# A change to a kernel

A Trainium2 kernel in raw Bass. Each change is traced through the code before it is run; then its result is given, and at the end why.

## The inputs

From the reference program:

~~~python
kernel_name = 'mk_seq_postln_d2_jaxref_r8_a2d4ea'
~~~

The reference program's inputs, by name, type and shape:

~~~text
L0_attn_x: float32 [8, 256, 256]
L0_attn_W_in: float32 [1024, 256]
L0_attn_conv_w: float32 [512, 1, 4]
L0_attn_conv_b: float32 [512]
L0_attn_W_out: float32 [256, 512]
L0_attn_W_mlp1: float32 [1024, 256]
L0_attn_W_mlp2: float32 [256, 1024]
L0_ffn_gate_w: float32 [32, 256]
L0_ffn_Wg: float32 [32, 256, 96]
L0_ffn_Wu: float32 [32, 256, 96]
L0_ffn_Wd: float32 [32, 96, 256]
L0_ffn_cWg: float32 [16, 256, 128]
L0_ffn_cWu: float32 [16, 256, 128]
L0_ffn_cWd: float32 [16, 128, 256]
L1_attn_Wq: float32 [256, 2048]
L1_attn_bq: float32 [2048]
L1_attn_Wk: float32 [256, 512]
L1_attn_bk: float32 [512]
L1_attn_Wv: float32 [256, 512]
L1_attn_bv: float32 [512]
L1_attn_Wo: float32 [2048, 256]
L1_attn_bo: float32 [256]
L1_ffn_gate_weight: float32 [16, 256]
L1_ffn_gate_up_weights: float32 [16, 352, 256]
L1_ffn_down_weights: float32 [16, 256, 176]
L1_ffn_shared_gate_up: float32 [704, 256]
L1_ffn_shared_down: float32 [256, 352]
~~~

## The kernel

This version passes the check below. Parts that the changes do not touch are left out, as marked.

~~~python
from contextlib import ExitStack
import numpy as np
import concourse.bass as bass
from concourse import mybir
ALU = mybir.AluOpType
ACT = mybir.ActivationFunctionType
AX_X = mybir.AxisListType.X
F32 = mybir.dt.float32
F32R = mybir.dt.float32r
BF16 = mybir.dt.bfloat16
U32 = mybir.dt.uint32
U16 = mybir.dt.uint16
P = 128
D = 256
DC = D // P
N_TOK = 8 * 256
SEQ = 256
BLK = 512
N_BLK = N_TOK // BLK
BPH = 2
N_HALF = N_BLK // BPH
TT = BLK // P
D_IN = 512
CT = D_IN // P
TAPS = 4
D_MLP = 4 * D
MT = D_MLP // P
# ... lines 28 to 34 left out
NE = 32
SMALL = 0.05
HEADS, DH, KV = 16, 128, 4
GRP = HEADS // KV
VP = 4
SCALE = float(1.0 / np.sqrt(np.float32(DH)))
# ... lines 41 to 43 left out
def build_program(nc, xT, w_mix, conv_wb, gw0, gw1, moe_w, sel, w_att, att_b, ident_d, outT):
    with ExitStack() as keep:
# ... lines 46 to 48 left out
        def sem(name):
            return keep.enter_context(nc.semaphore(name))
        xh = sb("xh", [P, DC, N_TOK], F32R)
        xl = sb("xl", [P, DC, N_TOK], F32R)
# ... lines 53 to 55 left out
        mean_w = sb("mean_w", [P, P])
        half_c = sb("half_c", [P, 1])
        one_c = sb("one_c", [P, 1])
        iota_f = sb("iota_f", [P, NE])
        ln_r = [sb(f"ln_r{i}", [P, DC, BLK]) for i in range(2)]
# ... lines 61 to 64 left out
        convw = sb("convw", [P, CT, TAPS + 1])
        attb = sb("attb", [P, HEADS + KV + KV + DC])
        gwr = sb("gwr", [P, 2, DC, NE])
        gwh = sb("gwh", [P, 2, DC, NE], F32R)
        gwl = sb("gwl", [P, 2, DC, NE], F32R)
# ... lines 70 to 84 left out
        W_MIX = DC * 2 * D_IN + CT * D + DC * D_MLP + MT * D
# ... lines 86 to 88 left out
        with ExitStack() as phase:
            stack.append(phase)
            mixh = sb("mixh", [P, W_MIX], F32R)
            mixl = sb("mixl", [P, W_MIX], F32R)
# ... lines 93 to 98 left out
        with ExitStack() as tables:
# ... lines 100 to 103 left out
            with ExitStack() as phase:
                stack.append(phase)
                xp = [sb(f"xp{i}", [P, 2, SEQ + TAPS - 1]) for i in range(2)]
                cacc = [sb(f"cacc{i}", [P, 2, SEQ]) for i in range(2)]
                sxc = sb("sxc", [P, BLK])
                sz = [sb(f"sz{i}", [P, BLK]) for i in range(2)]
# ... lines 110 to 149 left out
        ps = keep.enter_context(nc.psum_tensor("ps", [P, 8, BLK], F32))
        STAT = 7
        def f32(ap):
            return ap.bitcast(F32)
        def cols(b):
            return bass.ds(b * BLK, BLK)
        const_in = sem("const_in")
        const_ready = sem("const_ready")
        gwl_ready = sem("gwl_ready")
# ... lines 159 to 164 stand in the diff
        n_sum = sem("n_sum")
        n_stat = sem("n_stat")
        n_in = sem("n_in")
        n_pow = sem("n_pow")
# ... lines 169 to 176 left out
        l_xh = sem("l_xh")
        l_xl = sem("l_xl")
        pad_zero = sem("pad_zero")
        xp_mm = sem("xp_mm")
# ... lines 181 to 186 stand in the diff
        y_hi = sem("y_hi")
        y_lo = sem("y_lo")
        mix_out = sem("mix_out")
        x1_done = sem("x1_done")
# ... lines 191 to 245 left out
        R1, R2, LN = "first", "second", "layer"
        LAST = N_BLK - 1
        order = [(R1, 0), (R1, 1)]
        for b in range(N_BLK):
            order += [(LN, b - 1)] * (b >= 1) + [(R2, b)] * (b < LAST) + [(R1, b + 2)] * (b + 2 < N_BLK) + [(R2, LAST)] * (b == LAST - 1)
        order += [(LN, k) for k in range(N_BLK - 1, 4 * N_BLK)]
        rank = {norm: n for n, norm in enumerate(order)}
        r_rank = {norm: n for n, norm in enumerate(x for x in order if x[0] != LN)}
        LN_OFF = rank[(LN, N_BLK)] - N_BLK
        def ln_rank(k):
            return rank[(LN, k)] if isinstance(k, int) else k + LN_OFF
        def r_of(k):
            if not isinstance(k, int):
# ... lines 259 to 268 stand in the diff
        def att_norms(b):
            if isinstance(b, int) and b == 0:
                k = 2 * N_BLK - 2
                return {3: k, 8: k + 1}, {4: k, 11: k + 1}, {7: k, 12: k + 1}
# ... lines 273 to 278 left out
        RAWW = 1024
        N_RAW_A = W_MIX // RAWW
# ... lines 281 to 322 left out
        def first_tile(phase_d, half):
            return (N_HALF * TILES_0 + half * TILES_1) if phase_d else half * TILES_0
        block = keep.enter_context(nc.Block())
        @block.sync
# ... lines 327 to 333 stand in the diff
            x_load(a_x, 0, ax_in)
            mix_load(0)
            mix_load(1)
            sp.dma_start(ident[:], ident_d).then_inc(const_in, 16)
            sp.dma_start(convw[:], conv_wb).then_inc(const_in, 16)
            sp.dma_start(attb[:], att_b).then_inc(const_in, 16)
            sp.dma_start(gwr[:, 0], gw0).then_inc(const_in, 16)
            sp.dma_start(gwr[:, 1], gw1).then_inc(const_in, 16)
            mix_load(2)
            x_load(a_xr, 0, axr_in)
            sp.wait_ge(n_x, rank[(R1, 0)] + 1)
# ... lines 345 to 347 left out
            for b in range(1, N_BLK):
                if b + 1 < N_BLK:
                    sp.wait_ge(n_x, rank[(R1, b)] + 1)
                    x_load(a_x, b + 1, ax_in)
                if b < LAST:
                    sp.wait_ge(l_r, b)
                    x_load(a_xr, b, axr_in)
            def att_load(c):
                if not isinstance(c, int):
                    sp.wait_ge(att_lo, c)
                sp.dma_start(raw[:], w_att[:, bass.ds(c * RAWW, RAWW)]).then_inc(att_in, 16)
            def tile_loads(g, t, s, first=False):
                if not first:
                    sp.wait_ge(w_lo, g - 1)
                sp.dma_start(wraw[s][:], moe_w[t]).then_inc(w_in[s], 16)
                if not first:
                    sp.wait_ge(e_c, BPH * (g - 1))
                sp.dma_start(selt[s][:].bitcast(U16), sel[t]).then_inc(sel_in[s], 16)
            sp.wait_ge(mix_out, N_BLK)
            for half in range(N_HALF):
# ... lines 368 to 377 left out
                sp.wait_ge(e_g, 1)
# ... lines 379 to 387 left out
            sp.wait_ge(e_dn, BPH * N_HALF * TILES_0)
            for b in range(N_BLK):
                if b:
                    sp.wait_ge(v_mm, b * VP)
                sp.wait_ge(l_xl, N_BLK + b + 1)
                sp.dma_start(f32(xbh[:]), f32(xh[:, :, b * BLK:(b + 1) * BLK])).then_inc(xb_in, 16)
                sp.dma_start(f32(xbl[:]), f32(xl[:, :, b * BLK:(b + 1) * BLK])).then_inc(xb_in, 16)
            sp.wait_ge(v_mm, N_BLK * VP)
            sp.wait_ge(s_mm, N_BLK * HEADS)
# ... lines 397 to 404 left out
            for b in range(N_BLK):
                sp.wait_ge(n_x, ln_rank(3 * N_BLK + b) + 1)
                sp.dma_start(outT[:, :, b * BLK:(b + 1) * BLK], r_of(3 * N_BLK + b)[:]).then_inc(store, 16)
            sp.wait_ge(store, 16 * N_BLK)
        @block.gpsimd
        def _(pool):
            def norm_sum(n):
                pool.wait_ge(n_sq, n + 1)
                nc.gpsimd.tensor_tensor(n_sumb[:], n_sqb[:, 0], n_sqb[:, 1], ALU.add).then_inc(n_sum, 1)
            def norm_pow(n):
                pool.wait_ge(n_in, n + 1)
                nc.gpsimd.tensor_tensor(n_powb[:], n_inb[:], half_c[:].broadcast_to([P, TT]), ALU.pow).then_inc(n_pow, 1)
            def norm(n):
                norm_sum(n)
                norm_pow(n)
            def ln_sum(k):
                pool.wait_ge(l_r, k + 1)
                pool.wait_ge(n_stat, ln_rank(k))
                nc.gpsimd.tensor_tensor(n_sumb[:], r_of(k)[:, 0], r_of(k)[:, 1], ALU.add).then_inc(l_sum, 1)
            def ln(k):
                ln_sum(k)
                norm(ln_rank(k))
            def y_low(b, ct):
                pool.wait_ge(y_hi, b * CT + ct + 1)
# ... lines 429 to 439 stand in the diff
                nc.gpsimd.tensor_tensor(res(b)[:], res(b)[:], a_x1[:], ALU.add).then_inc(x01_done, 1)
                norm_pow(rank[(R2, b)])
            for b in range(LAST):
# ... lines 443 to 452 stand in the diff
                return nc.gpsimd.tensor_tensor(out, x, one_c[:].broadcast_to(list(x.shape)), ALU.mult)
            def tile_split(g, s, first=False):
                pool.wait_ge(w_in[s], 8 * (g - s) + 16)
                if not first:
# ... lines 457 to 459 left out
                nc.gpsimd.tensor_tensor(wl[s][:], wraw[s][:], f32(wh[s][:]), ALU.subtract).then_inc(w_lo, 1)
            def att_split(c):
                pool.wait_ge(att_in, 16 * c + 16)
                at = bass.ds(c * RAWW, RAWW)
                pool_round(atth[:, at], raw[:]).then_inc(att_hi, 1)
                pool.wait_ge(att_hi, c + 1)
                nc.gpsimd.tensor_tensor(attl[:, at], raw[:], f32(atth[:, at]), ALU.subtract).then_inc(att_lo, 1)
# ... lines 467 to 505 left out
        def _(act):
            def mix_split_hi(c):
                act.wait_ge(mix_in[c % 2], 16 * (c // 2 + 1))
                nc.scalar.copy(mixh[:, c * RAWW:(c + 1) * RAWW], ln_r[c % 2][:].rearrange("p a b -> p (a b)")).then_inc(mix_hi, 1)
# ... lines 510 to 513 left out
            def rms_hi(i, b):
                act.wait_ge(n_x, rank[(i, b)] + 1)
                if i == R1 and b >= 1:
                    act.wait_ge(z_mm, b * CT)
                if i == R2 and b == LAST:
                    act.wait_ge(z_mm, N_BLK * CT)
                elif i == R2 and b >= 1:
                    act.wait_ge(m1_mm, b * MT)
                nc.scalar.copy((hh[0] if i == R1 else h_of(b)[0])[:], n_sqb[:]).then_inc(r_hh, 1)
            def rms_sq(i, b):
                if i == R1:
                    act.wait_ge(ax_in, 16 * (b + 1))
                else:
                    act.wait_ge(x1_done, b + 1)
                n = rank[(i, b)]
                if n:
                    act.wait_ge(r_hl, r_rank[(i, b)])
                norm_sq(n, a_x if i == R1 else a_x1)
            def ln_sq(k):
                act.wait_ge(l_xc, k + 1)
                norm_sq(ln_rank(k), r_of(k))
            def ln_hi(k, b):
                act.wait_ge(n_x, ln_rank(k) + 1)
# ... lines 537 to 548 stand in the diff
                if b >= 1:
                    act.wait_ge(mix_out, b)
                nc.scalar.copy(yh[:, ct], yt[:]).then_inc(y_hi, 1)
            def relu(b, j):
                act.wait_ge(m1_mm, b * MT + j + 1)
                if b or j >= NR:
                    act.wait_ge(m2_mm, b * MT + j - NR + 1)
                nc.scalar.activation(rh[:, j % NR], ps[:, 4 + j % 3], ACT.Relu).then_inc(m1_hi, 1)
            def routing_out(u, i):
                ne = E0 if u < N_HALF else E1
                act.wait_ge(g_mm, u * BPH + i + 1)
                nc.scalar.copy(lgt[0:ne, i], ps[0:ne, STAT]).then_inc(g_lt, 1)
            def routing_act(u):
                act.wait_ge(g_dif, u + 1)
# ... lines 563 to 570 stand in the diff
            nc.scalar.copy(ident_r[:], ident[:]).then_inc(const_ready, 1)
            nc.scalar.copy(ident_b[:], ident[:]).then_inc(const_ready, 1)
            rms_hi(R1, 0)
            for b in range(-1, N_BLK - 1):
                if b >= 1:
                    ln_sq(b - 1)
                if b >= 0:
                    rms_sq(R2, b)
                if b < 0:
                    mix_split_hi(2)
                    rms_sq(R1, 1)
                xp_out(b + 1, 0)
                z_out(b + 1, 0)
# ... lines 584 to 587 left out
                xp_out(b + 1, 1)
                xc_act(b + 1, 0)
                z_out(b + 1, 1)
                y_high(b + 1, 0)
                if b >= 0:
# ... lines 593 to 632 stand in the diff
                    ln_sq(LAST - 1)
                if j == 6:
                    ln_hi(LAST - 1, LAST - 1)
            def step_silu(n, q):
                act.wait_ge(e_g, n + 1)
                nc.scalar.activation(sg[q][:], ps[:, 4], ACT.Silu).then_inc(e_sg, 1)
            def step_hi(n, q):
                act.wait_ge(e_t2, n + 1)
                nc.scalar.copy(ah[q][:], t2[q][:]).then_inc(e_ah, 1)
# ... lines 642 to 647 left out
            def sums_out(k0, done):
                act.wait_ge(e_dn, done)
                for q in range(BPH):
                    nc.scalar.copy(r_of(k0 + q)[:], ps[:, 2 * q:2 * q + 2]).then_inc(l_r, 1)
# ... lines 652 to 689 left out
            def head_q(b, h):
                act.wait_ge(q_mm, b * HEADS + h + 1)
                nc.scalar.activation(qh[h % 2][:], ps[:, q_bank(b, h)], ACT.Identity, bias=attb[:, h:h + 1]).then_inc(q_hi, 1)
            def head_exp(b, h):
                act.wait_ge(s_neg, b * HEADS + h + 1)
                for t in range(TT):
                    nc.scalar.activation(pr[h % 2][:, t], ps[:, 2 + t // 2, (t % 2) * SEQ:(t % 2 + 1) * SEQ], ACT.Exp,
                                         bias=smx[h % 2][:, t:t + 1], scale=SCALE,
                                         accum_out=ssum[h % 2][:, t:t + 1]).then_inc(s_exp, 1)
            def head_t(b, h):
                act.wait_ge(t_mm, b * HEADS + h + 1)
                nc.scalar.copy(pth[:], ps[:, 4:6].rearrange("p a (k q) -> p a k q", k=2)).then_inc(t_hi, 1)
            def head_o(b, h):
                act.wait_ge(o_mm, b * HEADS + h + 1)
                nc.scalar.activation(oh[:], ps[:, 7], ACT.Identity, bias=attb[:, HEADS + KV + h // GRP:HEADS + KV + h // GRP + 1]).then_inc(o_hi, 1)
            def kv_k(b, k):
                act.wait_ge(k_mm, b * KV + k + 1)
                nc.scalar.activation(kh[k % 2][:], ps[:, 6], ACT.Identity, bias=attb[:, HEADS + k:HEADS + k + 1]).then_inc(k_hi, 1)
            def value(b, g, h):
                act.wait_ge(v_mm, b * VP + g + 1)
                nc.scalar.copy(v_part(vh, g), ps[:, v_bank(b, g)].rearrange("p (t d) -> p t d", t=2)).then_inc(v_hi, 1)
            def att_sums(b):
                act.wait_ge(y_mm, b * HEADS + HEADS)
                for m in range(DC):
                    ins = nc.scalar.activation(ln_r[0][:, m], ps[:, m], ACT.Identity, bias=attb[:, HEADS + 2 * KV + m:HEADS + 2 * KV + m + 1])
                ins.then_inc(l_r, 1)
            def attention(b, first=False, last=False):
# ... lines 717 to 724 left out
                def taken(h):
                    if last and h < BPH:
                        routing_out(2, h)
# ... lines 728 to 731 left out
            attention(N_BLK - 1, last=True)
            for half in range(N_HALF):
                experts(True, half)
            for k in range(4 * N_BLK - BPH, 4 * N_BLK):
                ln_sq(k)
        @block.vector
        def _(dve):
            nc.vector.memset(mean_w[:], 1.0 / D).then_inc(const_ready, 1)
            nc.vector.memset(half_c[:], -0.5).then_inc(const_ready, 1)
            nc.vector.memset(one_c[:], 1.0).then_inc(const_ready, 1)
            for e in range(NE):
                ins = nc.vector.memset(iota_f[:, e:e + 1], float(e))
            ins.then_inc(const_ready, 1)
            for i in range(2):
                nc.vector.memset(xp[i][:, :, 0:TAPS - 1], 0.0).then_inc(pad_zero, 1)
            def mix_split_lo(c):
                dve.wait_ge(mix_hi, c + 1)
                o = c * RAWW
                nc.vector.tensor_tensor(mixl[:, o:o + RAWW], ln_r[c % 2][:].rearrange("p a b -> p (a b)"),
                                        f32(mixh[:, o:o + RAWW]), ALU.subtract).then_inc(mix_lo, 1)
            def norm_floor(n, layer):
                dve.wait_ge(n_stat, n + 1)
                if layer:
                    nc.vector.tensor_scalar(n_inb[:], ps[:, STAT, 0:TT], EPS, None, ALU.add).then_inc(n_in, 1)
                else:
                    nc.vector.tensor_scalar(n_inb[:], ps[:, STAT, 0:TT], TINY, None, ALU.max).then_inc(n_in, 1)
            def stat_bc():
                return ps[:, STAT:STAT + 1].broadcast_to([P, DC, BLK])
            def rms_mul(i, b):
                dve.wait_ge(n_bc, rank[(i, b)] + 1)
                x = a_x if i == R1 else a_x1
                nc.vector.tensor_tensor(n_sqb[:], x[:], stat_bc(), ALU.mult).then_inc(n_x, 1)
            def rms_lo(i, b):
                dve.wait_ge(r_hh, r_rank[(i, b)] + 1)
                high, low = (hh[0], hl[0]) if i == R1 else h_of(b)
                nc.vector.tensor_tensor(low[:], n_sqb[:], f32(high[:]), ALU.subtract).then_inc(r_hl, 1)
            def ln_center(k):
                dve.wait_ge(l_mean, k + 1)
                nc.vector.tensor_tensor(r_of(k)[:], r_of(k)[:], stat_bc(), ALU.subtract).then_inc(l_xc, 1)
            def ln_mul(k):
                dve.wait_ge(n_bc, ln_rank(k) + 1)
                nc.vector.tensor_tensor(r_of(k)[:], r_of(k)[:], stat_bc(), ALU.mult).then_inc(n_x, 1)
            def ln_lo(k, b):
                dve.wait_ge(l_xh, k + 1)
# ... lines 776 to 788 stand in the diff
                dve.wait_ge(xc_silu, b * CT + ct + 1)
                if b or ct:
                    dve.wait_ge(y_lo, b * CT + ct)
                nc.vector.tensor_tensor(yt[:], sxc[:], sz[ct % 2][:], ALU.mult).then_inc(y_prod, 1)
            def relu_lo(b, j):
                dve.wait_ge(m1_hi, b * MT + j + 1)
                nc.vector.scalar_tensor_tensor(out=rl[:, j % NR], in0=ps[:, 4 + j % 3], scalar=0.0, in1=f32(rh[:, j % NR]),
                                               op0=ALU.max, op1=ALU.subtract).then_inc(m1_lo, 1)
            def advance(table, n=1000):
                for _ in range(n):
                    if next(table, None) is None:
                        return
# ... lines 801 to 803 left out
            def routing_dve(u):
                def link(ins):
                    chain[0] += 1
                    ins.then_inc(g_dve, 1)
# ... lines 808 to 821 left out
                nc.vector.tensor_tensor(ex[:], lg[:], bc(lmx[:]), ALU.subtract).then_inc(g_dif, 1)
# ... lines 823 to 842 left out
                for t in range(HT):
                    ins = nc.vector.max(top[:, t], sc[:, t, 0:ne])
# ... lines 845 to 849 left out
                for t in range(HT):
                    ins = nc.vector.max_index(tix[:, t], top[:, t], sc[:, t, 0:ne])
# ... lines 852 to 859 left out
                for k in range(TOP_K):
                    dst = msk if k == 0 else eqk
# ... lines 862 to 888 left out
                for i, c in enumerate((cw, cws) if layer == 0 else (cw,)):
                    for part in range(3):
                        if part < 2:
# ... lines 892 to 894 left out
                            link(nc.vector.tensor_tensor(c[:], c[:], cpart[i][:, :, part], ALU.subtract))
# ... lines 896 to 898 left out
                            nc.vector.tensor_copy(cpart[i][:, :, part], c[:]).then_inc(g_part, 1)
                            yield 1
            def routing_table(u, i):
# ... lines 902 to 914 stand in the diff
                dve.wait_ge(x01_done, b + 1)
                nc.vector.tensor_tensor(r_of(b)[:], ps[:, 2:4], res(b)[:], ALU.add).then_inc(l_r, 1)
            def mixer_sum(b):
                dve.wait_ge(mix_out, b + 1)
                if b < LAST:
                    dve.wait_ge(axr_in, 16 * (b + 1))
                nc.vector.tensor_tensor(a_x1[:], ps[:, 0:2], res(b)[:], ALU.add).then_inc(x1_done, 1)
            for b in range(-1, LAST):
# ... lines 923 to 925 left out
                if b >= 0:
                    mixer_sum(b)
                if b >= 1:
                    norm_floor(ln_rank(b - 1), True)
                conv(b + 1, 0)
                if b >= 1:
                    ln_mul(b - 1)
                if b >= 0:
# ... lines 934 to 988 stand in the diff
                if j == 1:
                    ln_center(LAST - 1)
                if j == 3:
                    norm_floor(ln_rank(LAST - 1), True)
                if j == 5:
                    ln_mul(LAST - 1)
                if j == 6:
                    ln_lo(LAST - 1, LAST - 1)
                advance(table, 5 if j < 5 else 3)
            mlp_sum(LAST)
            advance(table)
            for i in range(2):
                routing_table(0, i)
            def tile_dve(g, between=None, i0=0):
                for q in range(BPH):
# ... lines 1004 to 1006 left out
                    nc.vector.tensor_tensor(t1[:], ps[:, 5], sg[q][:], ALU.mult).then_inc(e_t1, 1)
                    dve.wait_ge(e_t1, n + 1)
                    dve.wait_ge(e_c, n + 1)
                    nc.vector.tensor_tensor(t2[q][:], ps[:, 6], t1[:], ALU.mult).then_inc(e_t2, 1)
                    dve.wait_ge(e_ah, n + 1)
                    nc.vector.tensor_tensor(al[q][:], t2[q][:], f32(ah[q][:]), ALU.subtract).then_inc(e_al, 1)
                    if between:
                        between(i0 + q)
            def experts(phase_d, half):
# ... lines 1016 to 1036 left out
                table = routing_dve(2 * phase_d + 1) if half == 0 else None
# ... lines 1038 to 1059 left out
            def head_q(b, h):
                dve.wait_ge(q_hi, b * HEADS + h + 1)
                nc.vector.scalar_tensor_tensor(out=ql[h % 2][:], in0=ps[:, q_bank(b, h)], scalar=attb[:, h:h + 1], in1=f32(qh[h % 2][:]),
                                               op0=ALU.add, op1=ALU.subtract).then_inc(q_lo, 1)
            def head_max(b, h):
# ... lines 1065 to 1067 left out
                nc.vector.tensor_scalar(smx[h % 2][:], smx[h % 2][:], -SCALE, None, ALU.mult).then_inc(s_neg, 1)
            def head_norm(b, h):
# ... lines 1070 to 1072 left out
                nc.vector.tensor_tensor(pr[h % 2][:], pr[h % 2][:], ssum[h % 2][:, :, None].broadcast_to([P, TT, SEQ]), ALU.mult).then_inc(s_prob, 1)
            def head_t(b, h):
                dve.wait_ge(t_hi, b * HEADS + h + 1)
                nc.vector.tensor_tensor(ptl[:].rearrange("p a k q -> p a (k q)"), ps[:, 4:6], f32(pth[:]).rearrange("p a k q -> p a (k q)"), ALU.subtract).then_inc(t_lo, 1)
            def head_o(b, h):
                dve.wait_ge(o_hi, b * HEADS + h + 1)
                nc.vector.scalar_tensor_tensor(out=ol[:], in0=ps[:, 7], scalar=attb[:, HEADS + KV + h // GRP:HEADS + KV + h // GRP + 1], in1=f32(oh[:]),
                                               op0=ALU.add, op1=ALU.subtract).then_inc(o_lo, 1)
            def kv_k(b, k):
                dve.wait_ge(k_hi, b * KV + k + 1)
                nc.vector.scalar_tensor_tensor(out=kl[k % 2][:], in0=ps[:, 6], scalar=attb[:, HEADS + k:HEADS + k + 1], in1=f32(kh[k % 2][:]),
                                               op0=ALU.add, op1=ALU.subtract).then_inc(k_lo, 1)
            def value(b, g, h):
                dve.wait_ge(v_hi, b * VP + g + 1)
                nc.vector.tensor_tensor(v_part(vl, g), ps[:, v_bank(b, g)].rearrange("p (t d) -> p t d", t=2),
                                        f32(v_part(vh, g)), ALU.subtract).then_inc(v_lo, 1)
            def attention(b, first=False, last=False):
                mean, var, factor = att_norms(b)
                table = routing_dve(2) if last else None
# ... lines 1092 to 1119 left out
        def _(pe):
            def norm_stat(n):
                pe.wait_ge(n_sum, n + 1)
                if not isinstance(n, int) or n:
                    pe.wait_ge(n_x, n)
                for t in range(TT):
                    mm = nc.tensor.matmul(ps[:, STAT, t:t + 1], n_sumb[:, t * P:(t + 1) * P], mean_w[:, 0:1], start=True, stop=True,
                                          skip_group_check=True)
                mm.then_inc(n_stat, 1)
# ... lines 1129 to 1132 left out
                                          start=True, stop=True, skip_group_check=True)
                mm.then_inc(n_bc, 1)
            def ln_mean(k):
                pe.wait_ge(l_sum, k + 1)
# ... lines 1137 to 1147 stand in the diff
                product(ps[:, bank], [(w_in_t(c, kind * CT + ct), (hh[0][:, c], hl[0][:, c])) for c in range(DC)])\
                    .then_inc(z_mm if kind else xp_mm, 1)
            def mix_product(b, ct):
# ... lines 1151 to 1156 stand in the diff
                    mm.then_inc(mix_out, 1)
            def mlp_up(b, j):
# ... lines 1159 to 1168 stand in the diff
                if b and j == 0:
                    pe.wait_ge(l_r, b)
                for m in range(DC):
                    mm = product(ps[:, 2 + m], [(w_m2_t(j, m), (rh[:, j % NR], rl[:, j % NR]))], first=j == 0, last=j == MT - 1)
                mm.then_inc(m2_mm, 1)
            def routing_logits(u, i):
                layer, half = divmod(u, N_HALF)
                ne = E0 if layer == 0 else E1
                pe.wait_ge(gwl_ready, 1)
                pe.wait_ge(l_xl, 2 * layer * N_BLK + half * BPH + i + 1)
# ... lines 1179 to 1183 left out
                product(ps[0:ne, STAT], [((gwh[:, layer, c, 0:ne], gwl[:, layer, c, 0:ne]),
                                          (xh[:, c, b * BLK:(b + 1) * BLK], xl[:, c, b * BLK:(b + 1) * BLK])) for c in range(DC)])\
                    .then_inc(g_mm, 1)
            def routing_columns(u):
                ne = E0 if u < N_HALF else E1
                pe.wait_ge(g_lt, (u + 1) * BPH)
# ... lines 1190 to 1204 stand in the diff
                        ln_mean(b - 1)
                    mix_product(b, 2)
                    mix_product(b, 3)
                    pe.wait_ge(r_hl, r_rank[(R1, b + 1)] + 1)
                project(b + 1, 0, 0)
                if b >= 1:
                    norm_stat(ln_rank(b - 1))
                project(b + 1, 0, 1)
                if b >= 1:
                    norm_bc(ln_rank(b - 1))
                project(b + 1, 1, 0)
                n = rank[(R2, b)] if b >= 0 else rank[(R1, 1)]
# ... lines 1217 to 1228 stand in the diff
                            mlp_up(b, j)
# ... lines 1230 to 1235 stand in the diff
                                norm_bc(rank[(R1, b + 2)])
                        else:
                            if j < BPH:
                                routing_logits(0, j)
                            if j == 2:
                                routing_columns(0)
                            if j in (2, 3):
                                for ct in range(2):
                                    mix_product(LAST, 2 * (j - 2) + ct)
# ... lines 1245 to 1249 left out
            pe.wait_ge(r_hl, r_rank[(R2, LAST)] + 1)
# ... lines 1251 to 1280 left out
            def tile_pe(g, s, half, table, first=False, before=None, after=None, i0=0):
                pe.wait_ge(w_lo, g + 1)
                for q in range(BPH):
# ... lines 1284 to 1300 left out
                    nc.tensor.matmul(ps[:, 6], selt[s][:], cwt[table][:, half, q * BLK:(q + 1) * BLK], start=True, stop=True).then_inc(e_c, 1)
# ... lines 1302 to 1352 left out
            def kv_k(b, k):
                if k or not isinstance(b, int) or b:
                    pe.wait_ge(q_lo, b * HEADS + k * GRP)
                product(ps[:, 6], [(w_k_t(c, k), (xh[:, c, cols(b)], xl[:, c, cols(b)])) for c in range(DC)]).then_inc(k_mm, 1)
# ... lines 1357 to 1550 left out
    for w, which in ((gate, 0), (up, 1), (down, 2)):
# ... lines 1552 to 1572 left out
def kernel(**inputs):
# ... lines 1574 to 1610 left out
    ins = [nc.dram_tensor(f"in_{k}", v.shape, mybir.dt.from_np(v.dtype), kind="ExternalInput").ap() for k, v in arrays.items()]
    out = nc.dram_tensor("out_t", (P, DC, N_TOK), F32, kind="ExternalOutput").ap()
    by = dict(zip(arrays, ins))
# ... lines 1614 to 1618 left out
~~~

## The check

Each version is built for the chip and then run in the instruction-level simulator with its race detector on. The run must end, and the outputs must be finite and agree with the reference within bounds. A version can fail by a data race, a semaphore race, a deadlock, NaN or inf, wrong values, a read of memory that it has not written, or a refusal by the build. The simulator fills memory that was never written with NaN and refuses most reads of bytes that still belong to an earlier tile.

## Change 1, to the kernel above

~~~diff
--- before.py
+++ after.py
@@ -159,6 +159,7 @@
         mix_in = [sem("mix_in0"), sem("mix_in1")]
         mix_hi = sem("mix_hi")
         mix_lo = sem("mix_lo")
+        mix_lo_g = sem("mix_lo_g")
         ax_in = sem("ax_in")
         axr_in = sem("axr_in")
         n_sq = sem("n_sq")
@@ -181,6 +182,7 @@
         z_mm = sem("z_mm")
         xp_ev = sem("xp_ev")
         z_ev = sem("z_ev")
+        conv_0 = sem("conv_0")
         conv_tap = sem("conv_tap")
         xc_silu = sem("xc_silu")
         y_prod = sem("y_prod")
@@ -259,10 +261,19 @@
                 return ln_r[0]
             return ln_r[{2 * N_BLK - 2: 1, 2 * N_BLK - 1: 0}.get(k, 0 if 2 * N_BLK <= k < 3 * N_BLK else k % 2)]
         ROUTE_AFTER = {0: rank[(R2, LAST - 1)] + 1, 1: ln_rank(N_BLK - 1) + 1, 2: ln_rank(3 * N_BLK - 3) + 1, 3: ln_rank(3 * N_BLK - 1) + 1}
+        def xp_bank(b, ct):
+            return 0 if 1 <= b < LAST and ct >= 2 else 4 + ct % 2
+        def z_bank(b, ct):
+            return 1 if 1 <= b < LAST and ct >= 2 else 6
         def res(b):
             return a_x if b == LAST else a_xr
         def h_of(b):
             return (hh[0], hl[0]) if b == LAST else (hh[1], hl[1])
+        MIX_V = 3
+        def mix_split_done(eng, n):
+            eng.wait_ge(mix_lo, min(n, MIX_V))
+            if n > MIX_V:
+                eng.wait_ge(mix_lo_g, n - MIX_V)
         def due_norms(phase_d, half):
             k0 = (3 if phase_d else 1) * N_BLK
             return [k0, k0 + 1] if half else [k0 - 1]
@@ -327,7 +338,7 @@
         def _(sp):
             def mix_load(c):
                 if c >= 2:
-                    sp.wait_ge(mix_lo, c - 1)
+                    mix_split_done(sp, c - 1)
                 sp.dma_start(ln_r[c % 2][:].rearrange("p a b -> p (a b)"), w_mix[:, c * RAWW:(c + 1) * RAWW]).then_inc(mix_in[c % 2], 16)
             def x_load(dst, b, done):
                 sp.dma_start(dst[:], xT[:, :, b * BLK:(b + 1) * BLK]).then_inc(done, 16)
@@ -429,11 +440,26 @@
                 if b >= 1:
                     pool.wait_ge(mix_out, b)
                 nc.gpsimd.tensor_tensor(yl[:, ct], yt[:], f32(yh[:, ct]), ALU.subtract).then_inc(y_lo, 1)
-            pool.wait_ge(const_ready, 7)
-            norm(rank[(R1, 0)])
+            def mix_split_lo(c):
+                pool.wait_ge(mix_hi, c + 1)
+                o = c * RAWW
+                nc.gpsimd.tensor_tensor(mixl[:, o:o + RAWW], ln_r[c % 2][:].rearrange("p a b -> p (a b)"),
+                                        f32(mixh[:, o:o + RAWW]), ALU.subtract).then_inc(mix_lo_g, 1)
+            def ln_lo(k):
+                pool.wait_ge(l_xh, k + 1)
+                nc.gpsimd.tensor_tensor(xl[:, :, k * BLK:(k + 1) * BLK], r_of(k)[:], f32(xh[:, :, k * BLK:(k + 1) * BLK]),
+                                        ALU.subtract).then_inc(l_xl, 1)
+            norm_sum(rank[(R1, 0)])
+            pool.wait_ge(const_ready, 4)
+            norm_pow(rank[(R1, 0)])
             norm(rank[(R1, 1)])
-            for ct in range(CT):
+            mix_split_lo(3)
+            y_low(0, 0)
+            mix_split_lo(4)
+            for ct in range(1, CT):
                 y_low(0, ct)
+            mix_split_lo(5)
+            mix_split_lo(6)
             def second(b):
                 pool.wait_ge(x1_done, b + 1)
                 norm_sum(rank[(R2, b)])
@@ -443,10 +469,16 @@
                 if b >= 1:
                     ln(b - 1)
                 second(b)
-                for ct in range(CT):
-                    y_low(b + 1, ct)
+                if b >= 1:
+                    ln_lo(b - 1)
+                y_low(b + 1, 0)
+                y_low(b + 1, 1)
                 if b + 2 < N_BLK:
-                    norm(rank[(R1, b + 2)])
+                    norm_sum(rank[(R1, b + 2)])
+                y_low(b + 1, 2)
+                if b + 2 < N_BLK:
+                    norm_pow(rank[(R1, b + 2)])
+                y_low(b + 1, 3)
             second(LAST)
             ln(LAST - 1)
             def pool_round(out, x):
@@ -537,12 +569,14 @@
                 nc.scalar.copy(xh[:, :, cols(b)], r_of(k)[:]).then_inc(l_xh, 1)
             def xp_out(b, ct):
                 act.wait_ge(xp_mm, b * CT + ct + 1)
-                nc.scalar.copy(xp[ct % 2][:, :, TAPS - 1:], ps[:, 4 + ct % 2].rearrange("p (a t) -> p a t", a=2)).then_inc(xp_ev, 1)
+                bank = ps[:, xp_bank(b, ct)].rearrange("p (a t) -> p a t", a=2)
+                nc.scalar.copy(xp[ct % 2][:, :, TAPS - 1:], bank).then_inc(xp_ev, 1)
+                nc.scalar.activation(cacc[ct % 2][:], bank, ACT.Identity, bias=convw[:, ct, TAPS:], scale=convw[:, ct, TAPS - 1:TAPS]).then_inc(conv_0, 1)
             def z_out(b, ct):
                 act.wait_ge(z_mm, b * CT + ct + 1)
-                nc.scalar.activation(sz[ct % 2][:], ps[:, 6], ACT.Silu).then_inc(z_ev, 1)
+                nc.scalar.activation(sz[ct % 2][:], ps[:, z_bank(b, ct)], ACT.Silu).then_inc(z_ev, 1)
             def xc_act(b, ct):
-                act.wait_ge(conv_tap, (b * CT + ct + 1) * TAPS)
+                act.wait_ge(conv_tap, (b * CT + ct + 1) * (TAPS - 1))
                 nc.scalar.activation(sxc[:], cacc[ct % 2][:].rearrange("p a t -> p (a t)"), ACT.Silu).then_inc(xc_silu, 1)
             def y_high(b, ct):
                 act.wait_ge(y_prod, b * CT + ct + 1)
@@ -563,8 +597,8 @@
                 nc.scalar.activation(ex[:], ex[:], ACT.Exp).then_inc(g_exp, 1)
                 if u < N_HALF:
                     nc.scalar.activation(sc[:], lg[:], ACT.Exp, scale=-1.0).then_inc(g_exp, 1)
+            rms_sq(R1, 0)
             mix_split_hi(0)
-            rms_sq(R1, 0)
             mix_split_hi(1)
             act.wait_ge(const_in, 5 * 16)
             nc.scalar.copy(gwh[:], gwr[:]).then_inc(const_ready, 1)
@@ -593,40 +627,56 @@
                     rms_hi(R2, b)
                 if b < 0:
                     mix_split_hi(4)
-                xp_out(b + 1, 2)
-                xc_act(b + 1, 1)
-                z_out(b + 1, 2)
-                y_high(b + 1, 1)
-                xp_out(b + 1, 3)
-                xc_act(b + 1, 2)
-                z_out(b + 1, 3)
-                y_high(b + 1, 2)
+                if b in (-1, LAST - 1):
+                    xp_out(b + 1, 2)
+                    xc_act(b + 1, 1)
+                    z_out(b + 1, 2)
+                    y_high(b + 1, 1)
+                    xp_out(b + 1, 3)
+                    xc_act(b + 1, 2)
+                    z_out(b + 1, 3)
+                    y_high(b + 1, 2)
                 if b < 0:
                     rms_hi(R1, 1)
                     xc_act(0, 3)
                     y_high(0, 3)
                     mix_split_hi(5)
                     mix_split_hi(6)
+                elif b < LAST - 1:
+                    for j in range(MT):
+                        relu(b, j)
+                        if j == 0:
+                            xc_act(b + 1, 1)
+                            y_high(b + 1, 1)
+                        if j == 1:
+                            xp_out(b + 1, 2)
+                            z_out(b + 1, 2)
+                            rms_sq(R1, b + 2)
+                        if j == 2:
+                            xc_act(b + 1, 2)
+                            y_high(b + 1, 2)
+                        if j == 4:
+                            xp_out(b + 1, 3)
+                            z_out(b + 1, 3)
+                        if j == 5:
+                            rms_hi(R1, b + 2)
+                            xc_act(b + 1, 3)
+                        if j == 6:
+                            y_high(b + 1, 3)
                 else:
                     for j in range(MT):
                         relu(b, j)
                         if j == 0:
                             xc_act(b + 1, 3)
                             y_high(b + 1, 3)
-                        if b + 2 < N_BLK:
-                            if j == 1:
-                                rms_sq(R1, b + 2)
-                            if j == 5:
-                                rms_hi(R1, b + 2)
-                        else:
-                            if j < BPH:
-                                routing_out(0, j)
-                            if j == 4:
-                                rms_sq(R2, LAST)
-                            if j == 5:
-                                routing_act(0)
-                            if j == 7:
-                                rms_hi(R2, LAST)
+                        if j < BPH:
+                            routing_out(0, j)
+                        if j == 4:
+                            rms_sq(R2, LAST)
+                        if j == 5:
+                            routing_act(0)
+                        if j == 7:
+                            rms_hi(R2, LAST)
             for j in range(MT):
                 relu(LAST, j)
                 if j == 2:
@@ -776,13 +826,12 @@
                 nc.vector.tensor_tensor(xl[:, :, cols(b)], r_of(k)[:], f32(xh[:, :, cols(b)]), ALU.subtract).then_inc(l_xl, 1)
             def conv(b, ct):
                 src, dst = xp[ct % 2], cacc[ct % 2]
-                dve.wait_ge(xp_ev, b * CT + ct + 1)
-                n = (b * CT + ct) * TAPS
-                nc.vector.tensor_scalar(dst[:], src[:, :, TAPS - 1:], convw[:, ct, TAPS - 1:TAPS], convw[:, ct, TAPS:],
-                                        ALU.mult, ALU.add).then_inc(conv_tap, 1)
-                for k in range(1, TAPS):
-                    w = TAPS - 1 - k
-                    dve.wait_ge(conv_tap, n + k)
+                dve.wait_ge(conv_0, b * CT + ct + 1)
+                n = (b * CT + ct) * (TAPS - 1)
+                for k in range(TAPS - 1):
+                    w = TAPS - 2 - k
+                    if k:
+                        dve.wait_ge(conv_tap, n + k)
                     nc.vector.scalar_tensor_tensor(out=dst[:], in0=src[:, :, w:w + SEQ], scalar=convw[:, ct, w:w + 1],
                                                    in1=dst[:], op0=ALU.mult, op1=ALU.add).then_inc(conv_tap, 1)
             def prod(b, ct):
@@ -902,13 +951,13 @@
                 dve.wait_ge(g_tr, tr_count(u, i) + 1)
                 nc.vector.tensor_copy(cwt[i][:, u % N_HALF], ps[0:3 * NE, STAT].bitcast(BF16)).then_inc(g_cwt, 1)
             mix_split_lo(0)
+            mix_split_lo(1)
             norm_floor(rank[(R1, 0)], False)
             rms_mul(R1, 0)
-            mix_split_lo(1)
+            rms_lo(R1, 0)
+            mix_split_lo(2)
             dve.wait_ge(const_ready, 7)
             nc.vector.tensor_tensor(gwl[:], gwr[:], f32(gwh[:]), ALU.subtract).then_inc(gwl_ready, 1)
-            rms_lo(R1, 0)
-            mix_split_lo(2)
             dve.wait_ge(pad_zero, 2)
             def mlp_sum(b):
                 dve.wait_ge(m2_mm, (b + 1) * MT)
@@ -934,55 +983,58 @@
                     norm_floor(rank[(R2, b)], False)
                 if b < 0:
                     norm_floor(rank[(R1, 1)], False)
-                    mix_split_lo(3)
                 conv(b + 1, 1)
                 if b >= 0:
                     rms_mul(R2, b)
                 else:
                     rms_mul(R1, 1)
                 prod(b + 1, 0)
-                if b >= 1:
-                    ln_lo(b - 1, b - 1)
                 if b >= 0:
                     rms_lo(R2, b)
-                if b < 0:
-                    mix_split_lo(4)
-                conv(b + 1, 2)
-                prod(b + 1, 1)
-                conv(b + 1, 3)
-                prod(b + 1, 2)
+                if b in (-1, LAST - 1):
+                    conv(b + 1, 2)
+                    prod(b + 1, 1)
+                    conv(b + 1, 3)
+                    prod(b + 1, 2)
                 if b < 0:
                     rms_lo(R1, 1)
                     prod(0, 3)
-                    mix_split_lo(5)
-                    mix_split_lo(6)
+                elif b < LAST - 1:
+                    for j in range(MT):
+                        relu_lo(b, j)
+                        if j == 0:
+                            prod(b + 1, 1)
+                        if j == 1:
+                            conv(b + 1, 2)
+                        if j == 2:
+                            prod(b + 1, 2)
+                        if j == 3:
+                            norm_floor(rank[(R1, b + 2)], False)
+                        if j == 4:
+                            conv(b + 1, 3)
+                        if j == 5:
+                            rms_mul(R1, b + 2)
+                        if j == 6:
+                            rms_lo(R1, b + 2)
+                            prod(b + 1, 3)
                 else:
-                    if b == LAST - 1:
-                        table = routing_dve(0)
+                    table = routing_dve(0)
                     for j in range(MT):
                         relu_lo(b, j)
                         if j == 0:
                             prod(b + 1, 3)
-                        if b + 2 < N_BLK:
-                            if j == 3:
-                                norm_floor(rank[(R1, b + 2)], False)
-                            if j == 5:
-                                rms_mul(R1, b + 2)
-                            if j == 6:
-                                rms_lo(R1, b + 2)
-                        else:
-                            if j == 2:
-                                advance(table, 1)
-                            if j == 3:
-                                mixer_sum(LAST)
-                            if j == 4:
-                                advance(table, 2)
-                            if j == 5:
-                                norm_floor(rank[(R2, LAST)], False)
-                            if j == 6:
-                                rms_mul(R2, LAST)
-                            if j == 7:
-                                rms_lo(R2, LAST)
+                        if j == 2:
+                            advance(table, 1)
+                        if j == 3:
+                            mixer_sum(LAST)
+                        if j == 4:
+                            advance(table, 2)
+                        if j == 5:
+                            norm_floor(rank[(R2, LAST)], False)
+                        if j == 6:
+                            rms_mul(R2, LAST)
+                        if j == 7:
+                            rms_lo(R2, LAST)
             mlp_sum(LAST - 1)
             for j in range(MT):
                 relu_lo(LAST, j)
@@ -1137,11 +1189,16 @@
                 pe.wait_ge(n_x, ln_rank(k))
                 nc.tensor.matmul(ps[:, STAT], mean_w[:], n_sumb[:], start=True, stop=True).then_inc(l_mean, 1)
             def project(b, ct, kind):
-                bank = (4 + ct % 2) if kind == 0 else 6
+                bank = z_bank(b, ct) if kind else xp_bank(b, ct)
                 n = b * CT + ct
-                if kind == 0 and n >= 2:
-                    pe.wait_ge(xp_ev, n - 1)
-                if kind == 1 and n >= 1:
+                beside = 1 <= b < LAST
+                if beside and ct == 2:
+                    pe.wait_ge(x1_done, b)
+                elif kind == 0 and beside and ct == 3:
+                    pe.wait_ge(conv_0, n)
+                elif kind == 0 and n >= 2:
+                    pe.wait_ge(conv_0, n - 1)
+                elif kind == 1 and n >= 1:
                     pe.wait_ge(z_ev, n)
                 if ct == 0 and b >= 2:
                     pe.wait_ge(m1_lo, (b - 1) * MT)
@@ -1151,6 +1208,9 @@
                 pe.wait_ge(y_lo, b * CT + ct + 1)
                 if b and ct == 0:
                     pe.wait_ge(x1_done, b)
+                    if b < LAST:
+                        pe.wait_ge(conv_0, (b + 1) * CT)
+                        pe.wait_ge(z_ev, (b + 1) * CT)
                 for m in range(DC):
                     mm = product(ps[:, m], [(w_out_t(ct, m), (yh[:, ct], yl[:, ct]))], first=ct == 0, last=ct == CT - 1)
                 if ct == CT - 1:
@@ -1159,10 +1219,11 @@
                 n = b * MT + j
                 if n >= 3:
                     pe.wait_ge(m1_lo, n - 2 if j >= 3 else b * MT)
+                so_far = (b + 1) * CT + (2 if b + 1 < LAST else CT)
                 if j < 2 and b + 1 < N_BLK:
-                    pe.wait_ge(xp_ev, (b + 2) * CT - 1 + j)
+                    pe.wait_ge(conv_0, so_far - 1 + j)
                 if j == 2 and b + 1 < N_BLK:
-                    pe.wait_ge(z_ev, (b + 2) * CT)
+                    pe.wait_ge(z_ev, (b + 1) * CT + (2 if b + 1 < LAST else CT))
                 product(ps[:, 4 + j % 3], [(w_m1_t(c, j), (h_of(b)[0][:, c], h_of(b)[1][:, c])) for c in range(DC)]).then_inc(m1_mm, 1)
             def mlp_down(b, j):
                 pe.wait_ge(m1_lo, b * MT + j + 1)
@@ -1190,15 +1251,16 @@
                 for t in range(HT):
                     mm = nc.tensor.transpose(ps[:, STAT, t * ne:(t + 1) * ne], lgt[0:ne, t // TT, (t % TT) * P:(t % TT + 1) * P], ident[0:ne, 0:ne])
                 mm.then_inc(g_col, 1)
+            pe.wait_ge(const_ready, 4)
+            norm_stat(rank[(R1, 0)])
             pe.wait_ge(const_ready, 7)
-            norm_stat(rank[(R1, 0)])
             norm_bc(rank[(R1, 0)])
-            pe.wait_ge(mix_lo, 2)
+            mix_split_done(pe, 2)
             pe.wait_ge(r_hl, 1)
             for b in range(-1, LAST):
                 if b >= 0:
                     if b == 0:
-                        pe.wait_ge(mix_lo, 3)
+                        mix_split_done(pe, 3)
                     mix_product(b, 0)
                     mix_product(b, 1)
                     if b >= 1:
@@ -1217,12 +1279,13 @@
                 norm_stat(n)
                 project(b + 1, 1, 1)
                 norm_bc(n)
-                for ct in range(2, CT):
-                    project(b + 1, ct, 0)
-                    project(b + 1, ct, 1)
+                if b in (-1, LAST - 1):
+                    for ct in range(2, CT):
+                        project(b + 1, ct, 0)
+                        project(b + 1, ct, 1)
                 if b >= 0:
                     if b == 0:
-                        pe.wait_ge(mix_lo, N_RAW_A)
+                        mix_split_done(pe, N_RAW_A)
                     pe.wait_ge(r_hl, r_rank[(R2, b)] + 1)
                     for j in range(MT + 2):
                         if j < MT:
@@ -1230,6 +1293,9 @@
                         if j >= 2:
                             mlp_down(b, j - 2)
                         if b + 2 < N_BLK:
+                            if j in (0, 3):
+                                for kind in range(2):
+                                    project(b + 1, 2 if j == 0 else 3, kind)
                             if j == 3:
                                 norm_stat(rank[(R1, b + 2)])
                             if j == 5:
~~~

### Trace

1. Hunks in order.
   - New semaphores `mix_lo_g`, `conv_0`.
   - `xp_bank`/`z_bank`: for b = 1, 2 and ct >= 2, PSUM banks 0 and 1, otherwise 4/5 and 6. `MIX_V = 3` and `mix_split_done`.
   - SP `mix_load` waits through `mix_split_done`.
   - Pool: `mix_split_lo` for chunks 3 to 6, `ln_lo` for k = 0, 1, `const_ready` waited at 4, `norm_sum`/`norm_pow` spread among `y_low`.
   - ACT: `xp_out` also writes the first conv term into `cacc`; `xc_act` counts three taps; `rms_sq(R1, 0)` comes first; for b = 0, 1 the ct 2 and 3 work moves into the MLP loop.
   - DVE: `conv` has three taps after `conv_0`; prologue reordered; chunks 3 to 6 and early `ln_lo` removed; MLP loop split.
   - PE: new waits in `project`, `mix_product`, `mlp_up`; `const_ready` at 4, then 7; projections ct 2, 3 inside the MLP loop.

2. Mix split counts. W_MIX = 2048 + 1024 + 2048 + 2048 = 7168, so seven chunks of 1024. DVE makes 0, 1, 2 on `mix_lo`; Pool makes 3 to 6 on `mix_lo_g`. `mix_load(5)` asks for 4 splits: `mix_lo >= 3` and `mix_lo_g >= 1`, so chunk 3 is out of `ln_r[1]`. `mix_load(6)` asks for `mix_lo_g >= 2`, so chunk 4 is out of `ln_r[0]`. PE's `mix_split_done(pe, N_RAW_A)` asks for 3 and 4. Each semaphore has one incrementing engine.

3. Could Pool's split reads meet a later write of `ln_r`? The DVE's `mlp_sum(0)` writes `ln_r[0]` after `x01_done >= 1`, which Pool raises in `second(0)`, issued after `mix_split_lo(6)`. For the new `ln_lo(0)` at Pool's b = 1, the next writer of `ln_r[0]` is `mlp_sum(2)`, which waits `x01_done >= 3`, raised by `second(2)` after `ln_lo(0)` on Pool. All use the same partitions per core. No reuse fault appears.

4. Conv. `xp_out` reads its bank twice, then raises `conv_0`. The scale and bias are [P, 1] slices of `convw`; ACT has waited `const_in >= 80` by then. An ACTIVATE takes per-partition scale and bias and can read PSUM. `conv(b, ct)` waits `conv_0 >= b*4+ct+1`; the `xp` copy is an earlier ACT instruction, and the Trainium skill states that ACT's queue is strict FIFO. Taps: three per conv, so `xc_act(1, 1)` waits 18, exactly through n = 5. `xp_out(1, 2)` overwriting `xp[0]` and `cacc[0]` follows `xc_act(1, 0)` on ACT, which waited for 15 taps. This closes.

5. PSUM, b = 0 in PE's loop. `project(1, 0, 0)` n = 4 waits `conv_0 >= 3` (n = 2 left bank 4). `mlp_up(0, 0)`: so_far = 6, waits `conv_0 >= 5`; j = 1 waits 6; j = 2 waits `z_ev >= 6`. At j = 0, `project(1, 2, ...)` writes banks 0 and 1 after `x1_done >= 1`, when `mixer_sum(0)` has read them. At j = 3, kind 0 waits `conv_0 >= 7` and kind 1 `z_ev >= 7`. `mix_product(1, 0)` then waits `conv_0 >= 8`, `z_ev >= 8`. For b = 3, the old banks return: `project(3, 2, 0)` waits `conv_0 >= 13`, and ct 0 waits `m1_lo >= 16`. Banks are guarded in each trip.

6. Deadlock in the new MLP loop, b = 0? PE at j = 3 waits `conv_0 >= 7`, raised by ACT at j = 1 after `relu(0, 1)`, needing `m1_mm >= 2` from PE's j = 1. PE's `norm_stat` at j = 3 needs Pool's `norm_sum`, which needs ACT's `rms_sq` at j = 1 and Pool's `y_low(1, 1)`; that needs `y_hi >= 6` from ACT j = 0. DVE's `norm_floor` at j = 3 follows `prod(1, 2)` at j = 2, needing `xc_silu` 7 from ACT j = 2, fed by DVE's `conv(1, 2)` at j = 1. `norm_pow` sits behind `y_low(1, 2)`, fed by ACT j = 2; PE's `norm_bc` is at j = 5. `prod(1, 3)` at j = 6 needs `xc_silu` 8 from ACT j = 5 and `y_lo >= 7`. No cycle in the printed lines; the value of `NR` is left out.

7. `yt`, `sxc`, `sz`: `z_out(1, 3)` writes `sz[1]` after ACT's `y_high(1, 1)` waited `y_prod >= 6`; `xc_act(1, 3)` follows `y_high(1, 2)`. `hh[0]`: `rms_hi(R1, 2)` waits `z_mm >= 8`, the last reader `project(1, 3, 1)`. Closed.

8. `l_xl` now has two incrementing engines: Pool for k = 0, 1 and DVE from k = 2. DVE's `ln_lo(2)` follows `ln_mul(2)`, which needs Pool's `ln(2)`, behind `ln_lo(1)` on Pool. The increments are therefore in one order.

9. `const_ready` at 4. Who increments it? DVE: `mean_w`, `half_c`, `one_c` and the last `iota_f` memset, 4 in all. ACT: `copy(gwh...)`, `copy(ident_r...)`, `copy(ident_b...)`, 3 in all. The total is 7, so every wait at 7 names one set. The new waits `pool.wait_ge(const_ready, 4)` and `pe.wait_ge(const_ready, 4)` intend the four memsets. Are ACT's three ordered after them, or after these waits? ACT before them has `rms_sq(R1, 0)` (`ax_in`), `mix_split_hi(0)` and `(1)` (`mix_in`), and `act.wait_ge(const_in, 5 * 16)`. Those are DMA counts, and SP issues those loads with no wait on DVE (`mix_load(0)`, `mix_load(1)` and the constant loads have none). The body of `norm_sq` is left out, but it serves every norm and the printed prologue gives it nothing from DVE to wait on for rank 0.

10. So three ACT increments plus one DVE increment can also make 4. Then `half_c` (second memset), read by `norm_pow`, may be unwritten; with three ACT increments and `mean_w` done, Pool could go ahead early. On likely timings the memsets finish first, as the constants come behind about 1.5 MiB of DMA, so values would probably be right. Timing is not an order, however: the engines synchronise only through semaphores. Splitting `mix_lo_g` from `mix_lo` avoids exactly this for the splits, but `const_ready` kept both engines.

11. Weighing. Banks, tap counts, chunk counts and the interleaved loop close on printed waits. What remains open is the partial wait at 4 on a semaphore with two unordered incrementing engines, early in the prologue, on Pool and on PE. It holds on every schedule as an ambiguous wait, whether or not `half_c` is late. Forecast: the race detector refuses it as a semaphore race; a resulting data race on `half_c` or `mean_w` is the less likely report.

Verdict before the run: it fails with a semaphore race (chance of passing: 24 in 100).

### Result

The version failed with a semaphore race.

~~~text
SemaphoreRace: Activation (I-900) increments semaphore 101:const_ready from 4 to 5 and is not ordered after PE (I-5410)'s wait for it >= 4, which can be met by DVE (I-2662) (incremented it to 1), DVE (I-2663) (incremented it to 2), DVE (I-2664) (incremented it to 3), DVE (I-2696) (incremented it to 4) and also by DVE (I-2662) (incremented it to 1), DVE (I-2663) (incremented it to 2), DVE (I-2664) (incremented it to 3) and this update: on hardware the wait may pass after either.
~~~

## Trying a fix

Steps 9 and 10 found this. Activation's I-900, the 4 to 5 update of `const_ready`, is unordered with PE I-5410's wait at 4, which DVE I-2662, I-2663, I-2664 and I-2696 should meet. Ordering ACT's first increment after those four also covers Pool's wait.

~~~diff
--- before.py
+++ after.py
@@ -602,4 +602,5 @@
             mix_split_hi(1)
             act.wait_ge(const_in, 5 * 16)
+            act.wait_ge(const_ready, 4)
             nc.scalar.copy(gwh[:], gwr[:]).then_inc(const_ready, 1)
             nc.scalar.copy(ident_r[:], ident[:]).then_inc(const_ready, 1)
~~~

ACT's three increments now follow the four DVE memsets, so a count of 4 names only those on PE, Pool and ACT, while 7 still means all. The memsets open the DVE block and wait on nothing, so no cycle arises. The main risk is a fault hidden until now in the interleaved loop or in `l_xl`, incremented by Pool and then DVE; their printed waits close. Chance of passing: 83 in 100.

The patched version passed the check.

The pass confirms that the added wait cures the fault for PE and Pool alike; it was not run on a chip. It gives up an overlap: ACT's three constant copies, which read no memset output, now wait for DVE's fourth increment. "four DVE memsets" miscounts: DVE issues 3 + 32 with four increments. That the interleaved loop's "printed waits close" rested partly on left-out lines, such as the value of `NR`.

## Why change 1 failed

The rule is the message's: a wait that different increments can meet is refused, unless the uncounted increment is ordered after the wait or after the increments that the wait counted. Before the change, the printed waits on `const_ready` stood at 7, the full total, which one set alone can meet.

On a chip the engines synchronise only through semaphores, so the wait could pass early. Even with three ACT increments and only `mean_w` done, Pool's `ALU.pow` would not read `half_c` unwritten: `norm_pow` also waits for `n_in`, which DVE raises in `norm_floor`, after all its memsets. PE reads only `mean_w`, DVE's first memset, already written in the pairing the message lists. So the printed lines show no wrong value from an early pass on either engine; not run on a chip.

The trace in hindsight. The forecast before the first run was right, and steps 9 and 10 decided it. The message names PE's wait; the trace held the same fault on both engines.

Step 10 is right about the count but false where it says that `half_c` may be unwritten when `norm_pow` reads it: `norm_pow` waits for `n_in >= n + 1`, raised by DVE's `norm_floor`, which DVE issues after its memsets.

Step 6 rested partly on `NR`, left out, and step 9 on the left-out body of `norm_sq`. The patched version keeps the bank, tap, chunk and MLP-loop changes, so the simulator's pass settles those doubts of steps 2 to 8 for the check, not for the chip.

To carry over. When a wait asks for a partial count on a semaphore that more than one engine raises, check whether another mix of increments can reach that count. If one can, order each uncounted increment after the wait or after the counted increments, or give each engine its own semaphore.
